# A change to a kernel

A Trainium2 kernel in raw Bass. Each change is traced through the code before it is run; then its result is given, and at the end why.

## The inputs

From the reference program:

~~~python
kernel_name = 'mk_seq_preln_d2_jaxref_r4_bf4af1'
~~~

The reference program's inputs, by name, type and shape:

~~~text
L0_attn_x: float32 [8, 512, 256]
L0_attn_W_in: float32 [256, 1024]
L0_attn_conv_k: float32 [4, 256, 512]
L0_attn_conv_b: float32 [512]
L0_attn_W_x: float32 [512, 96]
L0_attn_W_dt: float32 [64, 512]
L0_attn_b_dt: float32 [512]
L0_attn_A_log: float32 [512, 16]
L0_attn_D: float32 [512]
L0_attn_W_out: float32 [512, 256]
L0_ffn_ln1_w: float32 [256]
L0_ffn_ln1_b: float32 [256]
L0_ffn_ln2_w: float32 [256]
L0_ffn_ln2_b: float32 [256]
L0_ffn_conv_w: float32 [256, 1, 3]
L0_ffn_attn_w: float32 [256, 768]
L0_ffn_proj_w: float32 [256, 256]
L0_ffn_router_w: float32 [256, 4]
L0_ffn_expert_wv: float32 [4, 256, 2048]
L0_ffn_expert_proj: float32 [4, 1024, 256]
L1_attn_W_in: float32 [256, 1024]
L1_attn_conv_w: float32 [512, 1, 4]
L1_attn_ln_gamma: float32 [512]
L1_attn_ln_beta: float32 [512]
L1_attn_W_xproj: float32 [512, 33]
L1_attn_A_param: float32 [512, 16]
L1_attn_D: float32 [512]
L1_attn_W_out: float32 [512, 256]
L1_ffn_Wg: float32 [16, 256]
L1_ffn_bias_corr: float32 [16]
L1_ffn_W1: float32 [16, 128, 256]
L1_ffn_W2: float32 [16, 256, 128]
L1_ffn_Ws1: float32 [256, 256]
L1_ffn_Ws2: float32 [256, 256]
~~~

## The kernel

This version passes the check below. Parts that the changes do not touch are left out, as marked.

~~~python
from contextlib import ExitStack
import numpy as np
import concourse.bass as bass
from concourse import mybir
from concourse.alu_op_type import AluOpType as ALU
F32 = mybir.dt.float32
BF16 = mybir.dt.bfloat16
ACT = mybir.ActivationFunctionType
AX = mybir.AxisListType
NB = 8
T = 512
C = 256
STAGES = "ABCDE"
SIDE_A = 1.2
SIDE_B = 0.6
SIDE_D = 1.3
SIDE_E = 0.5
LB = (4, 8)
class Engine:
    def __init__(self, name, sem):
        self.name, self.sem, self.n, self.queue, self.met = name, sem, 0, [], {}
    def wait(self, *tokens):
        for t in tokens:
            if t is None:
                continue
            if isinstance(t, list):
                self.wait(*t)
                continue
            sem, value = t
            if self.met.get(id(sem), 0) < value:
                self.met[id(sem)] = value
                self.queue.append(lambda e, s=sem, v=value: e.wait_ge(s, v))
    def op(self, emit, *tokens):
        self.wait(*tokens)
        self.n += 1
        self.queue.append(lambda e: emit(e).then_inc(self.sem, 1))
        return (self.sem, self.n)
    def last(self):
        return (self.sem, self.n) if self.n else None
    def run(self, e):
        for f in self.queue:
            f(e)
    def tt(self, out, a, b, op, *w):
        return self.op(lambda e: e.tensor_tensor(out, a, b, op), *w)
    def ts(self, out, a, s1, s2, op0, op1, *w):
        if op1 is None:
            return self.op(lambda e: e.tensor_scalar(out, a, s1, None, op0), *w)
        return self.op(lambda e: e.tensor_scalar(out, a, s1, s2, op0, op1), *w)
    def stt(self, out, a, s, b, op0, op1, *w):
        return self.op(lambda e: e.scalar_tensor_tensor(out, a, s, b, op0, op1), *w)
    def copy(self, out, a, *w):
        if self.name == "scalar":
            return self.act(out, a, ACT.Copy, *w)
        return self.op(lambda e: e.tensor_copy(out, a), *w)
    def act(self, out, a, func, *w, bias=0.0, scale=1.0, accum=None):
        if accum is None:
            return self.op(lambda e: e.activation(out, a, func, bias=bias, scale=scale), *w)
        return self.op(lambda e: e.activation(out, a, func, bias=bias, scale=scale, accum_out=accum), *w)
    def recip(self, out, a, *w):
        return self.op(lambda e: e.reciprocal(out, a), *w)
    def memset(self, out, v, *w):
        return self.op(lambda e: e.memset(out, v), *w)
    def reduce(self, out, a, op, *w, negate=False):
        return self.op(lambda e: e.tensor_reduce(out, a, AX.X, op, negate=negate), *w)
class TensorQueue(Engine):
    def group(self, steps, *w):
        self.wait(*w)
        self.n += 1
        def emit(e):
            for o, l, r, a, z in steps:
                mm = e.matmul(o, l, r, start=a, stop=z)
            mm.then_inc(self.sem, 1)
        self.queue.append(emit)
        return (self.sem, self.n)
    def product(self, out, pairs, *w):
        k = len(pairs)
        return self.group([(out, l, r, i == 0, i == k - 1) for i, (l, r) in enumerate(pairs)], *w)
    def transposes(self, steps, ident, *w):
        self.wait(*w)
        self.n += 1
        def emit(e):
            for o, i in steps:
                mm = e.transpose(o, i, ident)
            mm.then_inc(self.sem, 1)
        self.queue.append(emit)
        return (self.sem, self.n)
class Buf:
    def __init__(self, ap):
        self.ap, self.free = ap, []
class Ring:
    def __init__(self, bufs):
        self.bufs, self.i = bufs, 0
    def next(self):
        b = self.bufs[self.i % len(self.bufs)]
        self.i += 1
        return b
class Stock:
    def __init__(self, bufs):
        self.bufs, self.back = bufs, list(bufs)
    def next(self):
        return self.back.pop(0)
    def give(self, b, *tokens):
        b.free = list(tokens)
        self.back.append(b)
class Arena:
    def __init__(self, tensor, start, end):
        self.t, self.at, self.end = tensor, start, end
    def take(self, shape, dt=F32, parts=128):
        n = int(np.prod(shape))
        w = n if dt == F32 else (n + 1) // 2
        a = self.t[0:parts, self.at:self.at + w]
        self.at += w
        assert self.at <= self.end, (self.at, self.end)
        if dt != F32:
            a = a.bitcast(dt)
        if len(shape) == 2:
            a = a.rearrange("p (a b) -> p a b", b=shape[1])
        elif len(shape) == 3:
            a = a.rearrange("p (a b c) -> p a b c", b=shape[1], c=shape[2])
        return a
    def buf(self, shape, dt=F32, parts=128):
        return Buf(self.take(shape, dt, parts))
def run_together(*gens):
    gens = [g for g in gens if g is not None]
    while gens:
        for g in list(gens):
            try:
                next(g)
            except StopIteration:
                gens.remove(g)
def spread(main, side, ratio):
    due = 0.0
    for _ in main:
        due += ratio
        while due >= 1 and side is not None:
            due -= 1
            if next(side, "end") == "end":
                side = None
    if side is not None:
        for _ in side:
            pass
class Side:
    def __init__(self, gen):
        self.gen, self.credit = gen, 0.0
    def step(self, budget):
        self.credit += budget
        while self.gen is not None and self.credit > 0:
            cost = next(self.gen, "end")
            if cost == "end":
                self.gen = None
            elif cost:
                self.credit -= cost
            else:
                return
    def drain(self):
        while self.gen is not None:
            self.step(1e9)
VECS = [("conv_b", 4), ("b_dt", 4), ("D0", 4), ("A_log", 64), ("ln1w", 2), ("ln1b", 2), ("ln2w", 2),
        ("ln2b", 2), ("convw", 6), ("conv1", 16), ("gamma", 4), ("beta", 4), ("even", 1), ("odd", 1)]
NV = sum(n for _, n in VECS)
def program(nc, d, out_dram):
    st = ExitStack()
    with st:
        NF = 53248 - 512
        Z = st.enter_context(nc.sbuf_tensor("Z", [128, NF], F32))
        PS = st.enter_context(nc.psum_tensor("PS", [128, 8, 512], F32))
        banks = [Buf(PS[:, i, :]) for i in range(8)]
        def sem(name):
            return st.enter_context(nc.semaphore(name))
        V = Engine("vector", sem("s_vector"))
        A = Engine("scalar", sem("s_scalar"))
        G = Engine("gpsimd", sem("s_gpsimd"))
        P = TensorQueue("tensor", sem("s_tensor"))
        S = Engine("sync", sem("s_sync"))
        engines = [V, A, G, P, S]
        def load(name, *pairs, after=()):
            s = sem("d_" + name)
            S.wait(*after)
            for i, (o, a) in enumerate(pairs):
                S.queue.append(lambda e, o=o, a=a: e.dma_start(o, a).then_inc(s, 16))
            return (s, 16 * len(pairs))
        def fence():
            now = [e.last() for e in engines[:4]]
            for e in engines:
                e.wait(now)
            for b in banks:
                b.free = []
        top = Arena(Z, 0, NF)
        X = top.take([32, 256])
# ... lines 190 to 195 left out
        at = 0
# ... lines 197 to 203 left out
        LO, MID, HI = 8960, 8960 + 8192, NF
# ... lines 205 to 214 left out
        G.wait(t_con)
        def b3(ap, n, shape):
            return ap.unsqueeze(n).to_broadcast(shape)
        def stats_buf(ar):
            return ar.take([4, 6]), ar.take([4, 2]), ar.take([4])
# ... lines 220 to 232 left out
        def turn(src, ring, put, k, *w):
            got = []
            for kb in range(k):
                bk = ring.next()
                t = P.transposes([(bk.ap[:, i * 128:(i + 1) * 128], src(i, kb)) for i in range(4)], ident,
                                 *w, bk.free)
                got.append((bk, t))
            yield 0
            for kb, (bk, t) in enumerate(got):
                bk.free = [put(kb, bk.ap, t)]
            return t
        def chain(items):
            after = None
            for make, take, cost in items:
                t = make()
                if after is not None:
                    after()
                after = (lambda take=take, t=t: take(t)) if take is not None else None
                yield cost
            yield 0
            after()
        def phase_a():
# ... lines 255 to 302 left out
            ready = {}
            def prep(b):
                s = b % 2
                t = yield from ln_tokens(lambda i: X[:, 4 * b + i, :], lambda i: n_tm[s][:, i, :], sb, 256, t_x[b], de[s].free)
                yield
                put = {}
                def evac(kb, bk, tp):
                    put[kb] = A.copy(n_fm[s][:, kb, :], bk, tp, du[s].free)
                    return put[kb]
# ... lines 312 to 316 left out
                    def make():
                        return P.product(bk.ap, [(win[:, k, m * 128:(m + 1) * 128], n_fm[s][:, k, :])
                                                 for k in range(2)], t_w, put[0], put[1], bk.free)
                    def take(t):
                        if m < 4:
                            tx.append(A.copy(xs.ap[:, m, 3:515], bk.ap, t, xs.free))
                        else:
                            tx.append(A.copy(zs[s].ap[:, m - 4, :], bk.ap, t, zs[s].free))
                        bk.free = [tx[-1]]
                        last["p"] = t
# ... lines 327 to 330 left out
                def convolve(m, w, bk):
                    g = m // 2
                    def make():
                        return P.group([(bk.ap, conv[:, w, k, m * 128:(m + 1) * 128],
                                         xs.ap[:, 2 * g + k, w:w + 512], w + k == 0, w + k == 4)
                                        for k in range(2)], t_w2, tx[3], bk.free)
                    def take(t):
                        last["u"] = A.act(u[s].ap[:, m, :], bk.ap, ACT.Identity, t, u[s].free,
                                          bias=vec["conv_b"][:, m:m + 1])
                        bk.free = [last["u"]]
                        last["p"] = t
                    return make, (take if w == 3 else None), 1.7
                def convolutions():
                    for m in range(4):
                        bk = ring.next()
                        for w in range(4):
                            yield convolve(m, w, bk)
# ... lines 348 to 365 left out
                def steps_of(m):
                    bk = ring.next()
                    def make():
                        return P.product(bk.ap, [(wdt[:, m * 128:(m + 1) * 128], dbc.ap[0:64, :])], td, bk.free)
                    def take(t):
                        last["e"] = A.act(de[s].ap[:, m, :], bk.ap, ACT.Exp, t, de[s].free,
                                          bias=vec["b_dt"][:, m:m + 1])
                        bk.free = [last["e"]]
                        last["p"] = t
                    return make, take, 0.85
# ... lines 376 to 385 left out
            def drive(k):
# ... lines 387 to 390 left out
                B = Bs.next()
# ... lines 392 to 406 left out
            def spread_c(k):
                b, n = steps[k]
                fin["c"] = P.product(Cb.ap, [(sel[:, 16 + n, :], bc3[b % 2].ap)], ready[b][2], Cb.free)
                if n == 15:
                    bc3[b % 2].free = [fin["c"]]
# ... lines 412 to 427 left out
            def gather(k):
                b, n = steps[k]
                for f, h in enumerate(held.pop(k)):
                    t = P.group([(ybank[2 * f + m].ap, ident, h.ap[:, m, :], n == 1, n == 15) for m in range(2)],
                                h.t, [y.free for y in ybank] if n == 1 else None)
                    hh.give(h, t)
                if n == 15:
                    finish(b, t)
            def finish(b, t):
                s = b % 2
                te, tq, tb, tu, tz = ready[b]
                yg = u[s].ap
                for m in range(4):
                    ty = V.stt(yg[:, m, :], yg[:, m, :], vec["D0"][:, m:m + 1], ybank[m].ap, ALU.mult, ALU.add, t)
                    ybank[m].free = [ty]
                fin["y"] = (b, V.tt(yg, yg, zs[s].ap, ALU.mult, ty, tz))
                zs[s].free = [fin["y"][1]]
            def put_out():
                b, ty = fin.pop("y")
                yg = u[b % 2].ap
                for i in range(0, 4, 2):
                    bk = ybank[i // 2]
                    t = P.group([(bk.ap[:, j * 256:(j + 1) * 256], yg[:, k, (i + j) * 128:(i + j + 1) * 128],
                                  wout[:, k, :], k == 0, k == 3) for j in range(2) for k in range(4)], ty, bk.free)
                    xx = X[:, 4 * b + i:4 * b + i + 2, :].rearrange("p a b -> p (a b)")
                    bk.free = [V.tt(xx, xx, bk.ap, ALU.add, t)]
                u[b % 2].free = [t]
            for _ in prep(0):
                pass
            K = len(steps)
# ... lines 458 to 480 left out
        def phase_b():
# ... lines 482 to 501 left out
            t_w = load("w_b", (wq, d["wqkv"].rearrange("(k p) m -> p k m", p=128)),
                       (wp, d["L0_ffn_proj_w"].rearrange("(k p) m -> p k m", p=128)),
                       (cs, d["rope"].rearrange("p (a b) -> p a b", b=512)), (mask, d["mask"]))
            V.wait(t_w)
            P.wait(V.copy(maskb, mask))
            P.wait(t_w, G.memset(hp.ap[:, :, 0:2], 0.0))
            V.wait(G.last())
            sbank, pbank, ybank, ring = Ring(banks[0:3]), Ring(banks[3:5]), banks[5], Ring(banks[6:8])
# ... lines 510 to 512 left out
            scr = [nc.dram_tensor(f"scr{i}", [128, 3, 512], BF16, kind="Internal").ap() for i in range(6)]
            stacked, values, last = {}, {}, {}
            A.queue.append(lambda e: e.preload_act_table_set("natural_log_exp_and_others"))
            def prep(b):
                s = b % 2
                t = yield from ln_tokens(lambda i: X[:, 4 * b + i, :], lambda i: R2[:, 4 * b + i, :], sb, 256)
# ... lines 519 to 521 left out
                def evac(kb, bk, t):
                    tp[kb] = A.act(hp.ap[:, kb, 2:514], bk, ACT.Identity, t, hp.free,
                                   bias=vec["ln1b"][:, kb:kb + 1], scale=vec["ln1w"][:, kb:kb + 1])
                    return tp[kb]
# ... lines 526 to 538 left out
                for m in range(2):
                    for which in range(2):
# ... lines 541 to 570 left out
                        S.wait(t, st_.free)
                        S.queue.append(lambda e, a=p3.ap, o=scr[at]: e.dma_start(o, a).then_inc(s_scr, 16))
                        last["scr"] = last.get("scr", 0) + 16
                        S.wait((s_scr, last["scr"]))
# ... lines 575 to 617 left out
            def flip(n):
# ... lines 619 to 626 left out
                E = V if i in (3, 1) else A
# ... lines 628 to 630 left out
            def weigh(n):
# ... lines 632 to 639 left out
                if n % 32 == 31:
# ... lines 641 to 647 left out
                    ybank.free = r.free = [tv]
                    tails.append(Side(tail(b, m, tv)))
            tails = []
            def tail(b, m, tv):
# ... lines 652 to 656 left out
                ys.free = [t]
                t = A.copy(yf.ap[:, m, :], bk.ap, t, yf.free if m == 0 else None)
                bk.free = [t]
                last["yf", b, m] = t
# ... lines 661 to 672 left out
                yf.free = [t]
            Side(prep(0)).drain()
            N = len(units)
            side = None
            for n in range(N + LB[1]):
                if n % 64 == 8 and n // 64 + 1 < NB:
                    side = Side(prep(n // 64 + 1))
                if n - LB[1] >= 0:
                    weigh(n - LB[1])
# ... lines 682 to 685 left out
                if tails:
                    tails[0].step(1)
                    if tails[0].gen is None:
                        tails.pop(0)
                if side is not None:
                    side.step(SIDE_B)
                    if n % 64 == 63:
                        side.drain()
            while tails:
                tails.pop(0).drain()
        def rank_pick(lg, out, n, k, ar, *w):
            gt, eq = ar
            m = lg.shape[1]
            shape = [128, m, n, n]
            row, col = lg.unsqueeze(2).to_broadcast(shape), lg.unsqueeze(3).to_broadcast(shape)
            te = V.tt(eq, row, col, ALU.is_equal, *w)
            yield 0
            tg = V.tt(gt, row, col, ALU.is_gt, *w)
            te = G.tt(eq, eq, tri[:, 0:n, 0:n].unsqueeze(1).to_broadcast(shape), ALU.mult, te)
            yield 0
            t = G.tt(gt, gt, eq, ALU.add, te, tg)
            yield 0
            yield 0
            f = "p a b c -> p (a b) c"
            o = out.rearrange("p a b -> p (a b)")
            t = V.reduce(o, gt.rearrange(f), ALU.add, t)
            return V.ts(o, o, float(k), None, ALU.is_lt, None, t)
        D = {}
        def weights_d(*w):
            ar = Arena(Z, MID, HI)
            Ab = ar.take([16, 512])
            rows = ar.take([3, 512])
            wout = ar.take([4, 256])
            win = ar.take([2, 1024])
            wxp = ar.take([4, 33])
            assert ar.at <= MID + 16384
            D["mem"] = Ab, rows, win, wxp, wout, ar
            t_a = load("a_d", (Ab, d["A_row"].partition_broadcast(128)), after=w)
            t_w = load("w_d", (win, d["L1_attn_W_in"].rearrange("(k p) m -> p k m", p=128)),
                       (wxp, d["L1_attn_W_xproj"].rearrange("(k p) m -> p k m", p=128)),
                       (wout, d["L1_attn_W_out"].rearrange("(k p) m -> p k m", p=128)),
                       (rows, d["rows"].partition_broadcast(128)))
            D["loads"] = t_w, t_a
        def phase_c():
            NE, NS, REG = 4, 35, 33 * 128
            ar = Arena(Z, MID, HI)
            wv = ar.take([NE * 4096])
            we = ar.take([NE * 2048])
            wr = ar.take([2, 4])
# ... lines 735 to 752 left out
            zero = ar.take([132]).bitcast(mybir.dt.int32)
            base = ar.at
            sbs = [stats_buf(ar) for _ in range(2)]
            lgs = [ar.buf([4, 4]) for _ in range(2)]
# ... lines 757 to 759 left out
            lists = nc.dram_tensor("lists", [NE * REG, 1], mybir.dt.int32, kind="Internal").ap()
            rows_n = nc.dram_tensor("rows_n", [4096, 256], F32, kind="Internal").ap()
            rows_y = nc.dram_tensor("rows_y", [NS * 128, 256], F32, kind="Internal").ap()
            t_r = load("w_r", (wr, d["L0_ffn_router_w"].rearrange("(k p) m -> p k m", p=128)), (upf, d["upper"]),
                       (tab, d["tab"]))
            t_z = V.memset(zero, 0)
            t_l = load("lists0", (lists.rearrange("(p n) o -> p (n o)", p=128), zero), after=(t_z,))
            tv = [load(f"w_cv{e}", (wv[:, 4096 * e:4096 * (e + 1)].rearrange("p (k m) -> p k m", k=2),
                                    d["L0_ffn_expert_wv"][e].rearrange("(k p) m -> p k m", p=128)),
                       (we[:, 2048 * e:2048 * (e + 1)].rearrange("p (k m) -> p k m", k=8),
# ... lines 770 to 776 left out
            s_rows, s_sc = [sem("d_rows0"), sem("d_rows1")], sem("d_scatter")
            st_ = {"sc": 0}
            routed = {}
            ring = Ring(banks[0:8])
            def prep(b):
                q, sb, lg, rk, h2, rt = nt[b % 2], sbs[b % 2], lgs[b % 2], rks[b % 2], h2s[b % 2], rts[b % 2]
                t = yield from ln_tokens(lambda i: R2[:, 4 * b + i, :], lambda i: q.ap[:, i, :], sb, 256, q.free)
                yield 0
                S.wait(t)
                S.queue.append(lambda e: e.dma_start(
                    rows_n[512 * b:512 * (b + 1)].rearrange("(i p) c -> p i c", p=128), q.ap).then_inc(s_rows[b % 2], 16))
                tp = {}
                def evac(kb, bk, t):
                    tp[kb] = V.ts(h2.ap[:, kb, :], bk, vec["ln2w"][:, kb:kb + 1], vec["ln2b"][:, kb:kb + 1],
                                  ALU.mult, ALU.add, t, h2.free)
                    return tp[kb]
                tt = yield from turn(lambda i, kb: q.ap[:, i, kb * 128:(kb + 1) * 128], ring, evac, 2, t)
                q.free = [tt, (s_rows[b % 2], 16 * (b // 2 + 1))]
                yield 0
                bk = ring.next()
                t = P.group([(bk.ap[:, 4 * i:4 * i + 4], h2.ap[:, k, i * 128:(i + 1) * 128], wr[:, k, :],
                              k == 0, k == 1) for i in range(4) for k in range(2)], tp[0], tp[1], bk.free)
                h2.free = [t]
                yield 0
                t = V.copy(lg.ap.rearrange("p a b -> p (a b)"), bk.ap[:, 0:16], t)
                bk.free = [t]
                o = oh[:, 4 * b:4 * b + 4, :]
                t = yield from rank_pick(lg.ap, o, 4, 1, rk, t)
                yield 0
                ob = ohb[:, 4 * b:4 * b + 4, :]
                tob = V.copy(ob, o, t)
                bk = ring.next()
                steps = []
                for i in range(5):
                    for j in range(min(i + 1, 4)):
                        steps.append((bk.ap[:, 4 * i:4 * i + 4], upper if j == i else onesb, ob[:, j, :],
                                      j == 0, j == min(i, 3)))
                t = P.group(steps, tob, bk.free)
                yield 0
                a = rt.ap.rearrange("p (i e) -> p i e", e=4)
                t2 = V.tt(a, bk.ap[:, 0:16].rearrange("p (i e) -> p i e", e=4), b3(run, 1, [128, 4, 4]), ALU.add, t,
                          st_.get("run"))
                t2 = V.tt(a, a, b3(ebase[:, 0:4], 1, [128, 4, 4]), ALU.add, t2)
                st_["run"] = V.tt(run, run, bk.ap[:, 16:20], ALU.add, t2)
                bk.free = [st_["run"]]
                t2 = V.tt(a, a, o, ALU.mult, t2)
                t2 = V.reduce(pos[:, 4 * b:4 * b + 4], a, ALU.add, t2)
                t2 = V.copy(posi[:, 4 * b:4 * b + 4], pos[:, 4 * b:4 * b + 4], t2)
                yield 0
                G.wait(t2)
                for i in range(4):
                    c = 4 * b + i
                    G.queue.append(lambda e, c=c: e.indirect_dma_start(
                        lists, bass.IndirectOffsetOnAxis(ap=posi[:, c:c + 1], axis=0), ids[:, c:c + 1],
                        None).then_inc(s_sc, 16))
                    st_["sc"] += 16
                routed[b] = t2
# ... lines 834 to 874 left out
            s_yo = [sem(f"d_yo{i}") for i in range(3)]
            G.wait(t_slot, (s_sc, st_["sc"]), [(q, 16 * NB // 2) for q in s_rows])
            state = {}
            def fetch(c):
                l, g = li.next(), gr.next()
                G.wait(l.free)
                G.queue.append(lambda e: e.indirect_dma_start(
                    l.ap.bitcast(mybir.dt.int32), None, lists,
                    bass.IndirectOffsetOnAxis(ap=start[:, c:c + 1], axis=0)).then_inc(s_li[c % 4], 16))
                state["l", c] = (l, g)
            def fetch2(c):
                l, g = state.pop(("l", c))
                G.wait((s_li[c % 4], 16 * (c // 4 + 1)), g.free)
                G.queue.append(lambda e: e.indirect_dma_start(
                    g.ap, None, rows_n,
                    bass.IndirectOffsetOnAxis(ap=l.ap.bitcast(mybir.dt.int32), axis=0)).then_inc(s_gr[c % 4], 16))
                t = (s_gr[c % 4], 16 * (c // 4 + 1))
                l.free = [t]
                state["g", c] = (g, t)
            def head(c):
                g, t = state.pop(("g", c))
                t = P.transposes([(hb.ap[:, k * 128:(k + 1) * 128], g.ap[:, k * 128:(k + 1) * 128])
                                  for k in range(2)], ident, t, hb.free)
                g.free = [t]
                h = hs.next()
                for k in range(2):
                    t2 = V.ts(h.ap[:, k, :], hb.ap[:, k * 128:(k + 1) * 128], vec["ln2w"][:, k:k + 1],
                              vec["ln2b"][:, k:k + 1], ALU.mult, ALU.add, t, h.free)
                hb.free = [t2]
                state["h", c] = (h, t2)
# ... lines 905 to 914 left out
                    def emit(e, n=n):
                        v = state["e", c]
                        for k in range(2):
                            mm = e.matmul(ub[n].ap, h.ap[:, k, :], wv[:, bass.ds(v * 4096 + (2048 * k + 512 * n), 512)],
                                          start=k == 0, stop=k == 1)
                        mm.then_inc(P.sem, 1)
# ... lines 921 to 931 left out
            def flips(c):
                x = state.pop(("x", c))
                a = af.next()
                for n in range(2):
# ... lines 936 to 939 left out
                    E = (A, V)[n]
                    t = E.copy(a.ap[:, 4 * n:4 * n + 4, :].rearrange("p a b -> p (a b)"), bk.ap, t, a.free)
                    bk.free = [t]
                    state["a", c, n] = t
                state["a", c] = a
            def downs(c):
                a = state.pop(("a", c))
                P.wait(state.pop(("a", c, 0)), state.pop(("a", c, 1)), db.free)
                P.n += 1
                def emit(e):
                    v = state["e", c]
                    for k in range(8):
                        mm = e.matmul(db.ap[:, 0:256], a.ap[:, k, :], we[:, bass.ds(v * 2048 + 256 * k, 256)],
                                      start=k == 0, stop=k == 7)
                    mm.then_inc(P.sem, 1)
                P.queue.append(emit)
                t = (P.sem, P.n)
                a.free = [t]
# ... lines 958 to 960 left out
                S.wait(t)
                S.queue.append(lambda e: e.dma_start(rows_y[128 * c:128 * (c + 1)], y.ap).then_inc(s_yo[c % 3], 16))
                y.free = [(s_yo[c % 3], 16 * (c // 3 + 1))]
            for c in range(4):
# ... lines 965 to 970 left out
            for c in range(NS + 1):
# ... lines 972 to 979 left out
                if c > 0:
                    if c == NS:
                        weights_d(state["up"])
                    downs(c - 1)
                if c < NS:
# ... lines 985 to 991 left out
            def back():
                for i in range(32):
                    g = gy.next()
                    G.wait(g.free)
                    G.queue.append(lambda e, i=i, g=g: e.indirect_dma_start(
                        g.ap, None, rows_y,
                        bass.IndirectOffsetOnAxis(ap=posy[:, i:i + 1], axis=0)).then_inc(s_gy[i % 8], 16))
                    t = V.tt(X[:, i, :], X[:, i, :], g.ap, ALU.add, t_x2, (s_gy[i % 8], 16 * (i // 8 + 1)))
                    g.free = [t]
                    D["x"][i // 4] = t
                    yield
            D["back"] = back()
            for _ in range(4):
                next(D["back"])
        def phase_d():
            Ab, rows, win, wxp, wout, ar = D["mem"]
            t_w, t_a = D["loads"]
            z0 = ar.buf([4, 512])
            sb, sb2 = stats_buf(ar), stats_buf(ar)
            pj = ar.buf([4, 33])
            dl = [ar.buf([4]) for _ in range(2)]
            bc = [ar.buf([4, 16]) for _ in range(2)]
            nf = ar.buf([2, 512])
            xp = ar.buf([4, 515])
            xc = ar.buf([4, 512])
            xn, xf = ar.buf([4, 512]), ar.buf([4, 512])
            nt = xf.ap[:, 0:2, :].rearrange("p a (b c) -> p (a b) c", c=256)
            assert ar.at <= MID + 24576
            low = Arena(Z, LO, MID)
            ee = Stock([low.buf([4, 512]) for _ in range(4)] + [ar.buf([4, 512]) for _ in range(2)])
            z = [z0, ar.buf([4, 512])]
            yv = Ring([ar.buf([512]) for _ in range(2)])
            yf = Ring([ar.buf([512]) for _ in range(2)])
            A.queue.append(lambda e: e.preload_act_table_set("natural_log_exp_and_others"))
            t = A.act(Ab, Ab, ACT.Exp, t_a)
            t = A.act(Ab, Ab, ACT.Ln, t, bias=one)
            t = V.ts(Ab, Ab, 0.1, 10.0, ALU.max, ALU.min, t)
            t_ab = V.ts(Ab, Ab, -1.0, None, ALU.mult, None, t)
            t0 = G.memset(xp.ap[:, :, 0:3], 0.0)
            V.wait(t0, t_w)
            P.wait(t_w)
            wb, ob, ring = Ring(banks[0:2]), Ring(banks[2:4]), Ring(banks[4:8])
            ready = {}
            state = {"side": None}
            def prep(b):
                s = b % 2
                t = yield from ln_tokens(lambda i: X[:, 4 * b + i, :], lambda i: nt[:, i, :], sb, 256, xf.free,
                                         D["x"][b])
                yield 0
                tp, last = {}, {}
                def evac(kb, bk, t):
                    tp[kb] = A.copy(nf.ap[:, kb, :], bk, t, nf.free)
                    return tp[kb]
                xf.free = [(yield from turn(lambda i, kb: nt[:, i, kb * 128:(kb + 1) * 128], ring, evac, 2, t))]
                yield 0
                def features(m):
                    bk = ring.next()
                    def make():
                        return P.product(bk.ap, [(win[:, k, m * 128:(m + 1) * 128], nf.ap[:, k, :])
                                                 for k in range(2)], tp[0], tp[1], bk.free)
                    def take(t):
                        last["x", m] = A.copy(xp.ap[:, m, 3:515], bk.ap, t, xp.free)
                        bk.free = [last["x", m]]
                    return make, take, 1.7
                yield from chain(features(m) for m in range(4))
                def gates(i):
                    bk = ring.next()
                    def make():
                        return P.product(bk.ap, [(nf.ap[:, k, i * 128:(i + 1) * 128], win[:, k, 512:1024])
                                                 for k in range(2)], bk.free)
                    def take(t):
                        last["z"] = A.copy(z[s].ap[:, i, :], bk.ap, t, z[s].free)
                        bk.free = [last["z"]]
                        last["p"] = t
                        w = vec["conv1"]
                        t = V.ts(xc.ap[:, i, :], xp.ap[:, i, 0:512], w[:, 4 * i:4 * i + 1], None, ALU.mult, None,
                                 last["x", i], xc.free)
                        for j in (1, 2, 3):
                            t = V.stt(xc.ap[:, i, :], xp.ap[:, i, j:j + 512], w[:, 4 * i + j:4 * i + j + 1],
                                      xc.ap[:, i, :], ALU.mult, ALU.add, t)
                        last["c"] = t
                    return make, take, 1.7
                yield from chain(gates(i) for i in range(4))
                nf.free = [last["p"]]
                xp.free = [last["c"]]
                yield 0
                tu = A.act(xc.ap, xc.ap, ACT.Silu, last["c"])
                tz = A.act(z[s].ap, z[s].ap, ACT.Silu, last["z"])
                A.queue.append(lambda e: e.preload_act_table_set("natural_log_exp_and_others"))
                yield 0
                yield 0
# ... lines 1083 to 1096 left out
                def evac2(kb, bk, t):
                    tf[kb] = A.act(xf.ap[:, kb, :], bk, ACT.Identity, t, xf.free,
                                   bias=vec["beta"][:, kb:kb + 1], scale=vec["gamma"][:, kb:kb + 1])
                    return tf[kb]
# ... lines 1101 to 1127 left out
            def tick():
                if state["side"] is not None:
                    state["side"].step(SIDE_D)
            def grow(u):
                b, i, half = units[u]
                live[u] = []
                for c in range(2):
                    q = ee.next()
                    n0 = 8 * half + 4 * c
                    t = A.act(q.ap, Ab[:, n0:n0 + 4, :], ACT.Exp, ready[b][1], t_ab, q.free,
                              scale=dl[b % 2].ap[:, i:i + 1])
                    live[u].append((q, t, n0))
                if i == 3 and half:
                    dl[b % 2].free = [t]
# ... lines 1142 to 1155 left out
            def total(u):
                b, i, half = units[u]
                qa, tq = live.pop(u)
                if not half:
                    live["w"] = wb.next()
                w = live["w"]
# ... lines 1162 to 1166 left out
                if half:
                    tails.append(Side(tail(b, i, w, t)))
            def tail(b, i, w, t):
                s = b % 2
# ... lines 1171 to 1184 left out
                bk = ob.next()
                o = bk.ap[:, 0:256]
                t = P.product(o, [(f.ap[:, k * 128:(k + 1) * 128], wout[:, k, :]) for k in range(4)], t, bk.free)
                f.free = [t]
                xx = X[:, 4 * b + i, :]
                bk.free = [V.tt(xx, xx, o, ALU.add, t)]
            onesrow = ar.take([128])[0:1, :]
            P.wait(V.memset(onesrow, 1.0))
            first, back = Side(prep(0)), D["back"]
            while first.gen is not None:
                first.step(1e9)
                for _ in range(2):
                    next(back, None)
            for _ in back:
                pass
            fence()
            N = len(units)
            grow(0)
            for u in range(N + 1):
                if u % 8 == 1 and u // 8 + 1 < NB:
                    state["side"] = Side(prep(u // 8 + 1))
                if u + 1 < N:
                    if (u + 1) % 8 == 0:
                        state["side"].drain()
                    grow(u + 1)
                tick()
                if u < N:
                    scale(u)
                tick()
                for tl in list(tails):
                    tl.step(1)
                    if tl.gen is None:
                        tails.remove(tl)
                tick()
                if u >= 1:
                    total(u - 1)
                tick()
            for tl in tails:
                tl.drain()
        def phase_e():
            ar = Arena(Z, LO, HI)
            w1 = ar.take([32, 128])
            w2 = ar.take([16, 256])
            ws1 = ar.take([2, 256])
            ws2 = ar.take([2, 256])
            wg = ar.take([2, 16])
            bias = ar.take([16])
            sb = stats_buf(ar)
            nt = ar.buf([4, 256])
            nf = [ar.buf([2, 512]) for _ in range(2)]
            rr = Ring([ar.buf([512]) for _ in range(3)])
            hd = Ring([ar.buf([512]) for _ in range(4)])
            cw = [ar.buf([4, 16]) for _ in range(2)]
            sc, sel_, ms = ar.take([4, 16]), ar.take([4, 16]), ar.take([4, 16])
            gs, gm, gp = ar.take([4, 4]), ar.take([4, 4]), ar.take([6, 16])
            rk4 = (ar.take([4, 4, 4]), ar.take([4, 4, 4]))
            rk16 = (ar.take([4, 16, 16]), ar.take([4, 16, 16]))
            sm = ar.take([4])
            t_w = load("w_e", (wg, d["Wg_t"].rearrange("(k p) m -> p k m", p=128)),
                       (ws1, d["Ws1_t"].rearrange("(k p) m -> p k m", p=128)),
                       (ws2, d["Ws2_t"].rearrange("(k p) m -> p k m", p=128)),
                       (bias, d["bias"].partition_broadcast(128)))
            te = [load(f"w_e{g}", (w1[:, 8 * g:8 * g + 8, :], d["W1_t"][4 * g:4 * g + 4].rearrange(
                "e (k p) m -> p (e k) m", p=128)), (w2[:, 4 * g:4 * g + 4, :],
                                                    d["W2_t"][4 * g:4 * g + 4].rearrange("e p m -> p e m")))
                  for g in range(4)]
            V.wait(t_w)
            P.wait(t_w)
            A.queue.append(lambda e: e.preload_act_table_set("natural_log_exp_and_others"))
            up, down, ring = Ring(banks[0:2]), Ring(banks[2:6]), Ring(banks[6:8])
            ready = {}
            outs = []
            def prep(b):
                s = b % 2
                t = yield from ln_tokens(lambda i: X[:, 4 * b + i, :], lambda i: nt.ap[:, i, :], sb, 256, nt.free)
                yield 0
                tp = {}
                def evac(kb, bk, t):
                    tp[kb] = A.copy(nf[s].ap[:, kb, :], bk, t, nf[s].free)
                    return tp[kb]
                nt.free = [(yield from turn(lambda i, kb: nt.ap[:, i, kb * 128:(kb + 1) * 128], ring, evac, 2, t))]
                yield 0
                bk = ring.next()
                t = P.group([(bk.ap[:, 16 * i:16 * i + 16], nf[s].ap[:, k, i * 128:(i + 1) * 128], wg[:, k, :],
                              k == 0, k == 1) for i in range(4) for k in range(2)], tp[0], tp[1], bk.free)
                flat = "p a b -> p (a b)"
                t = A.act(sc.rearrange(flat), bk.ap[:, 0:64], ACT.Exp, t, V.last(), scale=-1.0)
                bk.free = [t]
                yield 0
                t = V.ts(sc, sc, 1.0, None, ALU.add, None, t)
                t = V.recip(sc, sc, t)
                t = V.tt(ms, sc, b3(bias, 1, [128, 4, 16]), ALU.add, t)
                yield 0
                q = ms.rearrange("p a (g e) -> p (a g) e", e=4)
                pairs = [(0, 1), (0, 2), (0, 3), (1, 2), (1, 3), (2, 3)]
                for j, (x, y) in enumerate(pairs):
                    tg = G.tt(gp[:, j, :], q[:, :, x], q[:, :, y], ALU.add, t)
                yield 0
                tg = V.tt(gp[:, 0:3, :], gp[:, 0:3, :], gp[:, 3:6, :], ALU.max, tg)
                tg = V.tt(gp[:, 0, :], gp[:, 0, :], gp[:, 1, :], ALU.max, tg)
                tg = V.tt(gp[:, 0, :], gp[:, 0, :], gp[:, 2, :], ALU.max, tg)
                yield 0
                tg = yield from rank_pick(gp[:, 0, :].rearrange("p (a g) -> p a g", g=4), gm, 4, 2, rk4, tg)
                q2 = ms.rearrange("p a (g e) -> p (a g) e", e=4)
                t = V.tt(q2, q2, b3(gm.rearrange(flat), 2, [128, 16, 4]), ALU.mult, tg)
                yield 0
                t = yield from rank_pick(ms, sel_, 16, 4, rk16, t)
                t = V.tt(sel_, sel_, sc, ALU.mult, t)
                t = V.reduce(sm, sel_, ALU.add, t)
                t = V.ts(sm, sm, 1e-20, None, ALU.add, None, t)
                t = V.recip(sm, sm, t)
                t = V.tt(sel_, sel_, b3(sm, 2, [128, 4, 16]), ALU.mult, t)
                t = V.ts(cw[s].ap, sel_, 2.5, None, ALU.mult, None, t, cw[s].free)
                ready[b] = (tp[0], tp[1], t)
                yield 0
            def hidden(b, lhs, *w):
                s = b % 2
                bk = up.next()
                t = P.product(bk.ap, [(lhs(k), nf[s].ap[:, k, :]) for k in range(2)], list(ready[b][0:2]), bk.free, *w)
                r = rr.next()
                ta = A.act(r.ap, bk.ap, ACT.Relu, t, r.free)
                h = hd.next()
                h.t = V.tt(h.ap, r.ap, bk.ap, ALU.mult, ta, h.free)
                bk.free = r.free = [h.t]
                return h
            def experts(b):
                s = b % 2
                side = Side(prep(b + 1) if b + 1 < NB else iter(()))
                h0 = hidden(b, lambda k: ws1[:, k, 0:128])
                h1 = hidden(b, lambda k: ws1[:, k, 128:256])
                hq = {0: hidden(b, lambda k: w1[:, k, :], te[0])}
                for i in range(0, 4, 2):
                    bk = down.next()
                    t = P.group([(bk.ap[:, j * 256:(j + 1) * 256], hh.ap[:, (i + j) * 128:(i + j + 1) * 128],
                                  ws2[:, k, :], k == 0, k == 1) for j in range(2) for k, hh in ((0, h0), (1, h1))],
                                h0.t, h1.t, bk.free)
                    xx = X[:, 4 * b + i:4 * b + i + 2, :].rearrange("p a b -> p (a b)")
                    tx = V.tt(xx, xx, bk.ap, ALU.add, t)
                    bk.free = [tx]
                h0.free = h1.free = [t]
                for e in range(16):
                    if e < 15:
                        hq[e + 1] = hidden(b, lambda k: w1[:, 2 * (e + 1) + k, :], te[(e + 1) // 4])
                    h = hq.pop(e)
                    for i in range(0, 4, 2):
                        bk = down.next()
                        t = P.group([(bk.ap[:, j * 256:(j + 1) * 256], h.ap[:, (i + j) * 128:(i + j + 1) * 128],
                                      w2[:, e, :], True, True) for j in range(2)], h.t, bk.free)
                        for j in range(2):
                            xx = X[:, 4 * b + i + j, :]
                            tk = V.stt(xx, bk.ap[:, j * 256:(j + 1) * 256], cw[s].ap[:, i + j, e:e + 1], xx,
                                       ALU.mult, ALU.add, t, ready[b][2], tx)
                        bk.free = [tk]
                        if i == 0:
                            side.step(SIDE_E)
                    h.free = [t]
                    tx = tk
                    side.step(SIDE_E)
                side.drain()
                nf[s].free = [t]
                cw[s].free = [tk]
                outs.append(load(f"out{b}", (out_dram.rearrange("b (i p) c -> b p i c", p=128)[b],
                                             X[:, 4 * b:4 * b + 4, :]), after=(tk,)))
            Side(prep(0)).drain()
            for b in range(NB):
                experts(b)
            S.wait(outs)
        if "A" not in STAGES:
            t_x += [load(f"x{b}", (X[:, 4 * b:4 * b + 4, :], xin[b])) for b in range(1, NB)]
            for e_ in (V, A, G, P):
                e_.wait(t_x)
            V.copy(R2, X)
            fence()
            if "C" not in STAGES:
                weights_d()
                D["back"], D["x"] = iter(()), [None] * 8
        for name, phase in (("A", phase_a), ("B", phase_b), ("C", phase_c), ("D", phase_d), ("E", phase_e)):
            if name in STAGES:
                phase()
                if name != "C":
                    fence()
        if "E" not in STAGES:
            if "C" not in STAGES and "B" in STAGES:
                V.wait(V.last())
                V.tt(X, X, R2, ALU.add)
            ts = [load(f"out{b}", (out_dram.rearrange("b (i p) c -> b p i c", p=128)[b], X[:, 4 * b:4 * b + 4, :]),
                       after=(V.last(),)) for b in range(NB)]
            S.wait(ts)
        with nc.Block() as block:
            @block.sync
            def _(e):
                S.run(e)
            @block.tensor
            def _(e):
                P.run(e)
            @block.vector
            def _(e):
                V.run(e)
            @block.scalar
            def _(e):
                A.run(e)
            @block.gpsimd
            def _(e):
                G.run(e)
_RAW = ["L0_attn_x", "L0_attn_W_in", "L0_attn_conv_k", "L0_attn_W_x", "L0_attn_W_dt", "L0_attn_W_out",
        "L0_ffn_proj_w", "L0_ffn_router_w", "L0_ffn_expert_wv", "L0_ffn_expert_proj", "L1_attn_W_in",
        "L1_attn_W_xproj", "L1_attn_W_out"]
def _shape_constants():
# ... lines 1393 to 1405 left out
    cos, sin = np.tile(cos, (8, 1)), np.tile(sin, (8, 1))
# ... lines 1407 to 1418 left out
def _cols(v):
    v = np.asarray(v)
    v = v.reshape(v.shape[0] // 128, 128, -1)
    return np.ascontiguousarray(v.transpose(1, 0, 2)).reshape(128, -1)
def kernel(**inputs):
# ... lines 1424 to 1448 left out
    for name, a in arrays.items():
        feed[f"in_{name}"] = a
        d[name] = nc.dram_tensor(f"in_{name}", a.shape, mybir.dt.from_np(a.dtype), kind="ExternalInput").ap()
    out = nc.dram_tensor("out_0", (8, 512, 256), F32, kind="ExternalOutput").ap()
# ... lines 1453 to 1456 left out
~~~

## The check

Each version is built for the chip and then run in the instruction-level simulator with its race detector on. The run must end, and the outputs must be finite and agree with the reference within bounds. A version can fail by a data race, a semaphore race, a deadlock, NaN or inf, wrong values, a read of memory that it has not written, or a refusal by the build. The simulator fills memory that was never written with NaN and refuses most reads of bytes that still belong to an earlier tile. The race detector takes semaphore waits and drains, with what follows from them, as order. Queue order serves between TensorE's matmuls and transposes, except in the row-tile case below; on another engine it does not order a compute instruction's write after an earlier compute instruction's read, whatever the distance. It also counts as data races, when nothing orders them, two engines on one PSUM bank and 32-partition quadrant, reads included; two matmuls from different row tiles of one tiling mode into one bank and quadrant; and two Pool instructions in which different Q7 cores both read or both write the same 16 partitions, the cores being counted from each operand's start partition. A wait on an engine's compute instruction covers its earlier compute instructions. Most reads of SBUF or PSUM bytes last written under another tensor's name are refused, padding included.

## Change 1, to the kernel above

~~~diff
--- before.py
+++ after.py
@@ -710,7 +710,7 @@
             o = out.rearrange("p a b -> p (a b)")
             t = V.reduce(o, gt.rearrange(f), ALU.add, t)
             return V.ts(o, o, float(k), None, ALU.is_lt, None, t)
-        D = {}
+        D, E = {}, {}
         def weights_d(*w):
             ar = Arena(Z, MID, HI)
             Ab = ar.take([16, 512])
@@ -1017,6 +1017,10 @@
             xn, xf = ar.buf([4, 512]), ar.buf([4, 512])
             nt = xf.ap[:, 0:2, :].rearrange("p a (b c) -> p (a b) c", c=256)
             assert ar.at <= MID + 24576
+            at = MID + 8192 + 1536 + 1024
+            E["places"] = [(at + 2180 + 2048 + 72 + 132 + 8 + 128, ar.at), (at, at + 2180), (at + 2180, at + 4228),
+                           (MID + 24576 + 8192, HI)]
+            assert E["places"][0][0] == ar.at - 9228
             low = Arena(Z, LO, MID)
             ee = Stock([low.buf([4, 512]) for _ in range(4)] + [ar.buf([4, 512]) for _ in range(2)])
             z = [z0, ar.buf([4, 512])]
@@ -1203,6 +1207,13 @@
             for u in range(N + 1):
                 if u % 8 == 1 and u // 8 + 1 < NB:
                     state["side"] = Side(prep(u // 8 + 1))
+                if u == N - 8:
+                    E["program"] = phase_e()
+                    E["first"] = next(E["program"])
+                if u == N - 5:
+                    for q in E["nf"]:
+                        q.free = [V.last()]
+                    state["side"] = E["first"]
                 if u + 1 < N:
                     if (u + 1) % 8 == 0:
                         state["side"].drain()
@@ -1221,36 +1232,40 @@
                 tick()
             for tl in tails:
                 tl.drain()
+            E["first"].drain()
         def phase_e():
-            ar = Arena(Z, LO, HI)
+            ar = Arena(Z, *E["places"][0])
             w1 = ar.take([32, 128])
             w2 = ar.take([16, 256])
             ws1 = ar.take([2, 256])
-            ws2 = ar.take([2, 256])
             wg = ar.take([2, 16])
             bias = ar.take([16])
             sb = stats_buf(ar)
+            cw = [ar.buf([4, 16]) for _ in range(2)]
+            sm = ar.take([4])
+            ar = Arena(Z, *E["places"][1])
+            ws2 = ar.take([2, 256])
             nt = ar.buf([4, 256])
+            sc, sel_, ms = ar.take([4, 16]), ar.take([4, 16]), ar.take([4, 16])
+            ar = Arena(Z, *E["places"][2])
             nf = [ar.buf([2, 512]) for _ in range(2)]
+            E["nf"] = nf
+            ar = Arena(Z, *E["places"][3])
+            rk16 = (ar.take([4, 16, 16]), ar.take([4, 16, 16]))
+            gs, gm, gp = ar.take([4, 4]), ar.take([4, 4]), ar.take([6, 16])
+            rk4 = (ar.take([4, 4, 4]), ar.take([4, 4, 4]))
+            ar = Arena(Z, LO, MID)
             rr = Ring([ar.buf([512]) for _ in range(3)])
             hd = Ring([ar.buf([512]) for _ in range(4)])
-            cw = [ar.buf([4, 16]) for _ in range(2)]
-            sc, sel_, ms = ar.take([4, 16]), ar.take([4, 16]), ar.take([4, 16])
-            gs, gm, gp = ar.take([4, 4]), ar.take([4, 4]), ar.take([6, 16])
-            rk4 = (ar.take([4, 4, 4]), ar.take([4, 4, 4]))
-            rk16 = (ar.take([4, 16, 16]), ar.take([4, 16, 16]))
-            sm = ar.take([4])
+            now = [e.last() for e in (P, A, V, G)]
             t_w = load("w_e", (wg, d["Wg_t"].rearrange("(k p) m -> p k m", p=128)),
-                       (ws1, d["Ws1_t"].rearrange("(k p) m -> p k m", p=128)),
-                       (ws2, d["Ws2_t"].rearrange("(k p) m -> p k m", p=128)),
-                       (bias, d["bias"].partition_broadcast(128)))
+                       (bias, d["bias"].partition_broadcast(128)), after=now)
+            t_ws = load("w_es", (ws1, d["Ws1_t"].rearrange("(k p) m -> p k m", p=128)),
+                        (ws2, d["Ws2_t"].rearrange("(k p) m -> p k m", p=128)))
             te = [load(f"w_e{g}", (w1[:, 8 * g:8 * g + 8, :], d["W1_t"][4 * g:4 * g + 4].rearrange(
                 "e (k p) m -> p (e k) m", p=128)), (w2[:, 4 * g:4 * g + 4, :],
                                                     d["W2_t"][4 * g:4 * g + 4].rearrange("e p m -> p e m")))
                   for g in range(4)]
-            V.wait(t_w)
-            P.wait(t_w)
-            A.queue.append(lambda e: e.preload_act_table_set("natural_log_exp_and_others"))
             up, down, ring = Ring(banks[0:2]), Ring(banks[2:6]), Ring(banks[6:8])
             ready = {}
             outs = []
@@ -1266,14 +1281,14 @@
                 yield 0
                 bk = ring.next()
                 t = P.group([(bk.ap[:, 16 * i:16 * i + 16], nf[s].ap[:, k, i * 128:(i + 1) * 128], wg[:, k, :],
-                              k == 0, k == 1) for i in range(4) for k in range(2)], tp[0], tp[1], bk.free)
+                              k == 0, k == 1) for i in range(4) for k in range(2)], tp[0], tp[1], bk.free, t_w)
                 flat = "p a b -> p (a b)"
                 t = A.act(sc.rearrange(flat), bk.ap[:, 0:64], ACT.Exp, t, V.last(), scale=-1.0)
                 bk.free = [t]
                 yield 0
                 t = V.ts(sc, sc, 1.0, None, ALU.add, None, t)
                 t = V.recip(sc, sc, t)
-                t = V.tt(ms, sc, b3(bias, 1, [128, 4, 16]), ALU.add, t)
+                t = V.tt(ms, sc, b3(bias, 1, [128, 4, 16]), ALU.add, t, t_w)
                 yield 0
                 q = ms.rearrange("p a (g e) -> p (a g) e", e=4)
                 pairs = [(0, 1), (0, 2), (0, 3), (1, 2), (1, 3), (2, 3)]
@@ -1345,10 +1360,13 @@
                 cw[s].free = [tk]
                 outs.append(load(f"out{b}", (out_dram.rearrange("b (i p) c -> b p i c", p=128)[b],
                                              X[:, 4 * b:4 * b + 4, :]), after=(tk,)))
-            Side(prep(0)).drain()
+            yield Side(prep(0))
+            P.wait(t_ws)
+            A.queue.append(lambda e: e.preload_act_table_set("natural_log_exp_and_others"))
             for b in range(NB):
                 experts(b)
             S.wait(outs)
+            yield
         if "A" not in STAGES:
             t_x += [load(f"x{b}", (X[:, 4 * b:4 * b + 4, :], xin[b])) for b in range(1, NB)]
             for e_ in (V, A, G, P):
@@ -1360,7 +1378,15 @@
                 D["back"], D["x"] = iter(()), [None] * 8
         for name, phase in (("A", phase_a), ("B", phase_b), ("C", phase_c), ("D", phase_d), ("E", phase_e)):
             if name in STAGES:
-                phase()
+                if name == "E":
+                    if "program" not in E:
+                        E["places"] = [(LO + 8192 + 10000 * k, LO + 18192 + 10000 * k) for k in range(3)]
+                        E["places"].append((HI - 2816, HI))
+                        E["program"] = phase_e()
+                        next(E["program"]).drain()
+                    next(E["program"])
+                else:
+                    phase()
                 if name != "C":
                     fence()
         if "E" not in STAGES:
~~~

### Trace

1. Hunks in order.
 - `D, E = {}, {}` adds a dictionary.
 - `phase_d` records four `E["places"]`, all ranges of Z, with one assert.
 - The unit loop creates `phase_e()` at u = N-8. At u = N-5 it sets both `nf` frees and makes E's prep(0) the side.
 - `E["first"].drain()` follows the tails.
 - `phase_e` spreads its buffers over the places and puts `rr`, `hd` in LO..MID. It splits the load into `w_e` and `w_es` behind `now`, and drops `V.wait(t_w)`, `P.wait(t_w)`.
 - prep gains `t_w` on the router group and on the bias add.
 - `phase_e` becomes a generator with two yields. The driver calls `next`.

2. Layout of D, relative to MID. Ab 0..8192, rows ..9728, wout ..10752, win ..12800, wxp ..12932, z0 ..14980, two stats buffers (72) ..15052, pj ..15184, dl ..15192, bc ..15320. Then nf 1024, xp 2060, xc 2048, xn 2048 and xf 2048, in all 9228, ending at 24548. `at` = 10752. The sum 10752+2180+2048+72+132+8+128 = 15320 = 24548-9228, so the assert holds.

3. Capacities.
 - Place 0 takes 4096+4096+512+32+16+36+128+4 = 8920 of 9228.
 - Place 1 takes 512+1024+192 = 1728 of 2180.
 - Place 2 takes 2048 of 2048.
 - Place 3 runs from 32768 to HI (35584), 2816 words, and takes 2048+128+128 = 2304.
 - `rr` and `hd` take 3584 of 8192.
 No arena assert fires.

4. Is place 3 free of D's live buffers? After 24548 come two `ee` buffers (4096) to 28644, z[1] to 30692, `yv` to 31716 and `yf` to 32740. Then `onesrow = ar.take([128])[0:1, :]` takes at least 32740..32868. Any take in the omitted lines could only push it higher. Place 3 starts at 32768, since it uses the rounded 24576 plus 8192. So the first 100 words of `rk16[0]` lie on words 28..127 of `onesrow`, partition 0. This overlap is real; what matters is when `onesrow` is read last.

5. Who reads `onesrow`? The printed line is `P.wait(V.memset(onesrow, 1.0))`, so TensorE reads it. The reading matmul is in omitted lines (prep, scale, total or tail of D). If only prep(0..7) reads it, the last read is issued by u = 55, because the side is drained when (u+1) % 8 == 0; V later waits on P results, and the overlap would be harmless. If `total` or `tail` uses it, for instance to add a row from `rows` into bank `w` as a rank-one product, reads continue to u = 64. P alone gets the wait, and a 1-partition row of 128 ones has the shape of a stationary operand spanning 128 tokens, which fits the token-major `w` banks.

6. When is `rk16[0]` written? N = 64. E's prep starts at u = 59 with four ticks per trip, and each zero-cost yield ends a step. Besides the yields of ln_tokens (omitted, k), there are about 12 before `rank_pick(ms, ..., rk16)`. `te` writes `eq`, one yield follows, then `tg = V.tt(gt, ...)` writes `rk16[0]`, at about tick 14+k. For a small k that is trip 62 or 63. `total(62)` comes after the third tick of trip 63 and `total(63)` in trip 64. The write waits only on the chain of E's own prep tokens, not on P's reads of units 61 to 63. P's wait in total(62) names scaled products of trip 62, not this write. A `total` read would therefore be unordered with it.

7. Do the loads into place 0 hit live data? `now` takes the last tokens of P, A, V, G at u = 56, after prep(7) is drained and total(54). `S.wait(*after)` holds `w_e`, and the later loads sit behind it on S. D's nf, xp, xc, xf are prep buffers. xn is single while prep(b+1) runs beside the units of b, so the units cannot need it from a freed slot released later. This closes as far as printed.

8. Place 1 is win and wxp. `nt` and `sc` are written from u = 59 on; prep(7)'s P reads precede results that V consumes. Place 2 is z0, read by tails of b = 6. total(55) runs at u = 56, its tail steps at 57 and 58, then `q.free = [V.last()]` at 59. The A copies into `nf` wait for that token. Tail's own lines are omitted, but the offset fits.

9. Banks. E's ring is banks[6:8], while D's ring holds 4..7. The Buf objects are shared, but `turn` yields between the transposes and setting `bk.free`. If D's tail draws from D's ring, it could take bank 6 or 7 in that gap. Tail prints only `ob.next()` (banks 2, 3); its transposes are omitted. This stays open.

10. Removed waits. `t_w` now guards the router group and the bias add. P waits `t_ws` before `ws1` and `ws2` are used, and `te[...]` stays in `hidden`. The Exp in prep runs with the natural_log_exp set already loaded by D. `E["first"].drain()` precedes `fence()`, so clearing frees is safe, and `rr`, `hd` are touched only after it. At u = 63 the drain test does not run, as u+1 = N. No cycle of waits appears.

11. Weighing. All sums, loads and waits close except the 100-word overlap of `rk16[0]` with `onesrow`, and secondarily the banks. The place was computed as if `onesrow` did not exist, and it lies exactly past the last counted buffer. With a read of `onesrow` in the unit stages likely though not printed, the forecast is an unordered VectorE write against a TensorE read in Z, reported as a data race before values are compared. A pass remains possible if prep alone reads it.

Verdict before the run: it fails with a data race (chance of passing: 42 in 100).

### Result

The version failed with a data race.

~~~text
RaceCondition: Single-core race (core 0)
WRITE(Z) without proper synchronization with prior op READ(Z) which is PE instruction #7377, but this WRITE is only synchronized with PE instructions through #7364.
Prior Instruction I-13710 :  PE Matmult out=[dt.float32@PS_set:[[4096, 128], [1, 512]]] in=[dt.float32@Z_set+26368:[[52736, 1], [1, 512]], dt.float32@Z_set+49892:[[52736, 1], [1, 128]]] start_tensor_calc=False stop_tensor_calc=True tile_size=(32, 128) tile_position=(0, 0)  update:S[s_tensor]++1
Current Instruction I-21485 : DVE TensorTensor out=[dt.float32@Z_set+49920:[[52736, 128], [1, 1024]]] in=[dt.float32@Z_set+29568:[[52736, 128], [16, 4], [0, 16], [1, 16]], dt.float32@Z_set+29568:[[52736, 128], [1, 64], [0, 16]]] op=AluOpType.is_gt  update:S[s_vector]++1
~~~

## Trying a fix

Step 4 found this. The prior PE read of Z+49892, 128 words on one partition, is `onesrow`. The current DVE `is_gt` write at Z+49920 is `rk16[0]`, synchronized with PE only through #7364, before #7377. Place 3 must start past `onesrow`, at `ar.at + 8192 + 128`.

~~~diff
--- before.py
+++ after.py
@@ -1020,5 +1020,5 @@
             at = MID + 8192 + 1536 + 1024
             E["places"] = [(at + 2180 + 2048 + 72 + 132 + 8 + 128, ar.at), (at, at + 2180), (at + 2180, at + 4228),
-                           (MID + 24576 + 8192, HI)]
+                           (ar.at + 8192 + 128, HI)]
             assert E["places"][0][0] == ar.at - 9228
             low = Arena(Z, LO, MID)
~~~

At that line `ar.at` is MID+24548, so place 3 starts at MID+32868, where `onesrow` ends. It keeps 2716 words up to HI for the 2304 that it takes, so no assert fires. No other place moves and the queue order is unchanged. What remains is a second fault hidden behind the first, such as a bank shared by the omitted part of D's tail. The run had already reached a late stage of E's first prep, which favours a pass. Chance of passing: 86 in 100.

The patched version passed the check.

The pass confirms the cause. The count of 2716 words follows from the layout; the pass shows only that the 2304 words taken fit there. The patch cures the fault by removing the shared bytes; it adds no wait and gives up 100 spare words, none of the early start (the patched version was not run on a chip). "Place 3 must start past `onesrow`" is too strong: taking `onesrow` at another free place would also part them. The pass shows no bank race in the tail's left-out lines.

## Why change 1 failed

The rule comes from the message: a write to bytes that another engine reads earlier must be ordered after that read. Before the change, `fence()` between `phase_d` and `phase_e` supplied that order, as all of E's buffers were written behind it. The change moved E's prep(0) ahead of the fence, where only disjoint places or explicit tokens protect D's reads.

The Trainium skill's architecture page says engines run in parallel and only semaphores order them. On a chip the 0/1 comparison results could replace the ones before the matmul reads them: a possible corruption, not run.

The trace in hindsight. The forecast was right and by the real cause. Steps 4 to 6 decided it: the overlap, the TensorE reader and the unordered `tg = V.tt(gt, ...)`. Step 5 rested on left-out lines for the reader, and step 6 for the yields of `ln_tokens` and the wait in `total(62)`; the message confirms a matmul of `rows` against `onesrow` into bank 0, and a write ordered after TensorE only through #7364. Step 11's "exactly past the last counted buffer" is off by 28 words: `yf` ends at 32740 and the place began at 32768. Step 7 on xn, step 8 on the tail's reads and step 9 on banks 6 and 7 also rested on left-out lines; the patched version keeps all three arrangements and passes, which settles them for the checker only.

To carry over. When a later phase's buffers are placed by hand over an arena still in use, sum every take up to the arena's last one, small constants taken after the assert included, find the last use of each overlapped word, and order the new write after it or move one of the two buffers.
